# A change to a kernel

A Trainium2 kernel in raw Bass for eight cores. Each change is traced through the code before it is run; then its result is given, and at the end why.

## The inputs

From the reference program:

~~~python
kernel_name = 'mk_dlrm_tower_d1_rec_r8_1a91f6'
~~~

The reference program's inputs, by name, type and shape, before any split over the cores:

~~~text
dense_ctx: float32 [2048, 16]
ids: int32 [2048, 32]
tbl_0: float32 [1000, 256]
tbl_1: float32 [12500, 256]
tbl_2: float32 [1250, 256]
tbl_3: float32 [12500, 256]
tbl_4: float32 [1000, 256]
tbl_5: float32 [1000, 256]
tbl_6: float32 [1000, 256]
tbl_7: float32 [1000, 256]
tbl_8: float32 [12500, 256]
tbl_9: float32 [1250, 256]
tbl_10: float32 [1000, 256]
tbl_11: float32 [1250, 256]
tbl_12: float32 [1000, 256]
tbl_13: float32 [1250, 256]
tbl_14: float32 [1250, 256]
tbl_15: float32 [12500, 256]
tbl_16: float32 [1250, 256]
tbl_17: float32 [12500, 256]
tbl_18: float32 [1250, 256]
tbl_19: float32 [1250, 256]
tbl_20: float32 [12500, 256]
tbl_21: float32 [1000, 256]
tbl_22: float32 [12500, 256]
tbl_23: float32 [12500, 256]
tbl_24: float32 [1250, 256]
tbl_25: float32 [1000, 256]
tbl_26: float32 [1250, 256]
tbl_27: float32 [1250, 256]
tbl_28: float32 [1250, 256]
tbl_29: float32 [1000, 256]
tbl_30: float32 [1000, 256]
tbl_31: float32 [1000, 256]
W_top1: float32 [512, 512]
b_top1: float32 [512]
W_top2: float32 [512, 256]
b_top2: float32 [256]
W_top3: float32 [256, 1]
~~~

## The kernel

This version passes the check below.

~~~python
from contextlib import ExitStack
import concourse.bass as bass
from concourse import mybir
from concourse.alu_op_type import AluOpType as ALU
NCORES = 8
P = 128
NFIELD = 32
NDIM = 256
NCHUNK = NDIM // P
NDENSE = 16
NSLOT = P // NFIELD
NPAIR = NFIELD * (NFIELD - 1) // 2
NCLASS = 2
NROW = NFIELD // NCLASS
SKEW = NFIELD + NCLASS
RUN = SKEW // 2
NPICK = P
SIZES = (16, 16, 16, 8, 8)
PARTS = ((0, 1), (2,), (3,), (4,))
UNIT = 2
SINGLES = 2
ROUND = 4
RING = 16
AHEAD = 5
LOAD_BEHIND = (1, 5, 9, 13, 17, 21, 25, 29)
NHID = (4, 512, 256)
BATCH_BEFORE_DOTS = {"pick": 2}
BATCH_AFTER_DOTS = {"turn": 0, "features": 4}
LATE_BATCH_BEFORE_DOTS = {"pick": 2, "features": 7}
LATE_BATCH_AFTER_DOTS = {"turn": 0}
PART_BEFORE_DOTS = {"score": 12}
PART_AFTER_DOTS = {"layer1a": 4, "layer1b": 6, "flip": 8, "layer2": 10, "layer3": 14}
TILED_BEFORE_DOTS = {"score": 10}
TILED_AFTER_DOTS = {"layer1a": 4, "layer1b": 4, "flip": 6, "layer2": 8, "layer3": 12}
def pair_rows():
    rows = []
    for start in range(0, (NPAIR + NDENSE) // NCLASS, NPICK):
        for a in range(NCLASS):
            for feature in range(start, start + NPICK):
                n, k = divmod(feature, RUN)
                row, field = divmod(SKEW * n + k + 1, NFIELD)
                i, j = sorted((NCLASS * row + a, field))
                rows.append(NPAIR + n if i == j else i * (NFIELD - 1) - i * (i - 1) // 2 + j - i - 1)
    return rows
def batches():
    return [(sum(SIZES[:b]), n) for b, n in enumerate(SIZES)]
def part_ranges():
    starts = [first for first, n in batches()]
    return [(starts[p[0]], sum(SIZES[b] for b in p)) for p in PARTS]
def plan(ngroup):
    sizes = [UNIT] * ((ngroup - SINGLES) // UNIT) + [1] * SINGLES
    units = [(sum(sizes[:u]), n) for u, n in enumerate(sizes)]
    rounds = [(first, ROUND) for first in range(0, ngroup - ROUND, ROUND)] + [(ngroup - ROUND, ROUND // 2), (ngroup - ROUND // 2, ROUND // 2)]
    ends = [first + n for first, n in batches()]
    part_ends = [first + n for first, n in part_ranges()]
    last, last_part = len(ends) - 1, len(part_ends) - 1
    def stages_at(unit, of_batch, of_late_batch, of_part, of_tiled_part):
        first, n = unit
        at = [(stage, b) for b in range(last)
              for stage, after in (of_batch if b < last - 1 else of_late_batch).items()
              if first < ends[b] + after <= first + n]
        at += [(stage, p) for p in range(last_part - 1)
               for stage, after in (of_part if len(PARTS[p]) > 1 else of_tiled_part).items()
               if first < part_ends[p] + after <= first + n]
        return at
    stages = []
    for u, unit in enumerate(units):
        stages.append(("rows", u))
        stages += stages_at(unit, BATCH_BEFORE_DOTS, LATE_BATCH_BEFORE_DOTS, PART_BEFORE_DOTS,
                            TILED_BEFORE_DOTS)
        stages += [("dots", w) for w in (u - 1, u) if w >= 0 and (sum(units[w]) in ends) == (w == u)]
        stages += stages_at(unit, BATCH_AFTER_DOTS, LATE_BATCH_AFTER_DOTS, PART_AFTER_DOTS,
                            TILED_AFTER_DOTS)
    stages.append(("finish", last_part))
    return units, rounds, stages
def dlrm_tower(nc, early, basis, table, consts, out):
    fp32 = mybir.dt.float32
    int32 = mybir.dt.int32
    uint32 = mybir.dt.uint32
    ACT = mybir.ActivationFunctionType
    ncap = 1 + len(SIZES) * NROW
    ngroup = early.shape[1] - 1
    units, rounds, stages = plan(ngroup)
    batch = batches()
    nbatch, nunit = len(batch), len(units)
    last = nbatch - 1
    K1, nhid1, nhid2 = NHID
    M1 = nhid1 // P
    NHALF = K1 // NCLASS
    assert NHALF == 2 and NROW == NDENSE
    part = part_ranges()
    npart = len(part)
    last_part = npart - 1
    part_of = {b: p for p, of in enumerate(PARTS) for b in of}
    samples = [n * NSLOT for first, n in part]
    tiles = [P // n for n in samples]
    outs1 = [nhid1 // t for t in tiles]
    outs2 = [nhid2 // t for t in tiles]
    assert all(n * t == P for n, t in zip(samples, tiles))
    NXP = 2
    HALF_ROWS = NROW // NHALF
    unit_of_end = {first + n: u for u, (first, n) in enumerate(units)}
    round_ending = {unit_of_end[first + n]: r for r, (first, n) in enumerate(rounds)}
    round_of = {g: r for r, (first, n) in enumerate(rounds) for g in range(first, first + n)}
    dense_round = len(rounds) - 1
    batch_of = {g: b for b, (first, n) in enumerate(batch) for g in range(first, first + n)}
    ctx = ExitStack()
    with ctx:
        def sb(name, shape, dt=fp32):
            return ctx.enter_context(nc.sbuf_tensor(name, shape, dt))
        def pb(name, shape):
            return ctx.enter_context(nc.psum_tensor(name, shape, fp32))
        def sem(name):
            return ctx.enter_context(nc.semaphore(name))
        early_sb = sb("early_sb", [P, ngroup + 1], int32)
        basis_sb = sb("basis_sb", [P, P + ncap])
        places_sb = early_sb[:, 0:ngroup + 1]
        ident = basis_sb[:, 0:P]
        cap_dense = basis_sb[:, P:]
        row_of = sb("row_of", [P, ngroup], int32)
        rows = sb("rows", [P, ngroup, NDIM])
        rows_t = sb("rows_t", [P, RING, NCHUNK, P])
        dots = [sb(f"dots{b}", [P, NROW, NFIELD]) for b in range(nbatch)]
        square = [sb(f"square{b}", [P, 1 + NROW * SKEW]) for b in range(nbatch)]
        feat = sb("feat", [P, nbatch, NROW * RUN])
        consts_sb = sb("consts_sb", list(consts.shape))
        small_sizes = sorted({n for n in samples if n < P})
        widths = [M1, nhid2, nhid2, K1 * nhid1, M1 * nhid2]
        for n in small_sizes:
            widths += [nhid1 * n // P, nhid2 * n // P, nhid2 * n // P, n]
        starts = [sum(widths[:i]) for i in range(len(widths) + 1)]
        fields = [consts_sb[:, left:right] for left, right in zip(starts, starts[1:])]
        bias1_t, bias2, weight3, w1_flat, w2_flat = fields[0:5]
        small_parts = {n: fields[5 + 4 * i:9 + 4 * i] for i, n in enumerate(small_sizes)}
        w1_sb = w1_flat.rearrange("p (k n) -> p k n", n=nhid1)
        w2_sb = w2_flat.rearrange("p (k n) -> p k n", n=nhid2)
        feat_t = sb("feat_t", [P, K1, ngroup * NSLOT])
        sum1 = [sb(f"sum1_{p}", [P, outs1[p]]) for p in range(npart)]
        hid1 = [sb(f"hid1_{p}", [P, outs1[p]]) for p in range(npart)]
        weighed = [sb(f"weighed{p}", [P, outs2[p]]) for p in range(npart)]
        part_score = sb("part_score", [P, npart])
        y_row = sb("y_row", [1, ngroup * NSLOT])
        xp = [pb(f"xp{i}", [P, UNIT, NCHUNK, P]) for i in range(NXP)]
        gp = [pb(f"gp{i}", [P, ROUND * P]) for i in range(2)]
        mlp = [pb(f"mlp{i}", [P, nhid1]) for i in range(4)]
        early_loaded = sem("early_loaded")
        basis_loaded = sem("basis_loaded")
        consts_loaded = sem("consts_loaded")
        row_of_ready = sem("row_of_ready")
        gathered = [sem(f"gathered{g}") for g in range(ngroup)]
        transposed = sem("transposed")
        rows_t_act = sem("rows_t_act")
        rows_t_dve = sem("rows_t_dve")
        multiplied = sem("multiplied")
        dots_act = sem("dots_act")
        dots_dve = sem("dots_dve")
        turned = sem("turned")
        feat_ready = sem("feat_ready")
        first_ready = sem("first_ready")
        feat_transposed = sem("feat_transposed")
        feat_t_ready = sem("feat_t_ready")
        layer1_done = sem("layer1_done")
        sum1_ready = sem("sum1_ready")
        flipped = sem("flipped")
        hid1_ready = sem("hid1_ready")
        layer2_done = sem("layer2_done")
        part_score_ready = sem("part_score_ready")
        layer3_done = sem("layer3_done")
        y_ready = sem("y_ready")
        y_stored = sem("y_stored")
        def features_psum(b, h):
            return (xp[0][:, 0, 0, :], mlp[3][:, 0:P])[h] if b == last else mlp[1 + 2 * h][:, 0:P]
        def layer1_psum(p):
            return gp[0][:, 0:outs1[p]] if p == last_part else mlp[0][:, 0:outs1[p]]
        def flip_psum(p):
            return xp[0][:, 0, 0, 0:outs1[p]] if p == last_part else mlp[1][:, 0:outs1[p]]
        def layer2_psum(p):
            return xp[1][:, 0, 0, 0:outs2[p]] if p == last_part else mlp[2][:, 0:outs2[p]]
        def layer3_psum(p):
            return gp[1][0:1, 0:samples[p]] if p == last_part else mlp[3][0:1, 0:samples[p]]
        def sample_range(first, n):
            return slice(first * NSLOT, (first + n) * NSLOT)
        def rows_t_taken(engine, u):
            if u % 2 == 0:
                engine.wait_ge(rows_t_act, u // 2 + 1)
            else:
                engine.wait_ge(rows_t_dve, u // 2 + 1)
        def rows_t_at(u):
            first, n = units[u]
            return rows_t[:, first % RING:first % RING + n, :, :]
        def round_dots(r, slot):
            q = slice(NFIELD * slot, NFIELD * (slot + 1))
            first, n = rounds[r]
            b = batch_of[first]
            start = first - batch[b][0]
            block = gp[r % 2][q, 0:n * P].rearrange("p (g f) -> p g f", f=P)[:, :, q]
            return dots[b][q, start:start + n, :], block
        def dense_dots():
            first, n = rounds[dense_round]
            start = first - batch[last][0]
            return (dots[last][:, start:start + n, :],
                    gp[dense_round % 2][:, 0:n * NFIELD].rearrange("p (g f) -> p g f", f=NFIELD))
        def rounds_upto(b):
            return sum(batch_of[first] <= b for first, n in rounds)
        def y_place(p):
            return y_row[0:1, sample_range(*part[p])]
        block = ctx.enter_context(nc.Block())
        @block.sync
        def _(sp):
            sp.dma_start(early_sb[:, :], early).then_inc(early_loaded, 16)
            sp.dma_start(basis_sb[:, :], basis).then_inc(basis_loaded, 16)
            for i, g in enumerate(LOAD_BEHIND):
                part = slice(i * P // len(LOAD_BEHIND), (i + 1) * P // len(LOAD_BEHIND))
                sp.wait_ge(gathered[g], 16)
                sp.dma_start(consts_sb[part, :], consts[part, :]).then_inc(consts_loaded, 16)
            sp.wait_ge(y_ready, npart)
            sp.dma_start(out.rearrange("b w -> w b"), y_row[:, :]).then_inc(y_stored, 16)
            sp.wait_ge(y_stored, 16)
        @block.gpsimd
        def _(pool):
            pool.wait_ge(early_loaded, 16)
            for g in range(ngroup):
                nc.gpsimd.tensor_tensor(row_of[:, g:g + 1], places_sb[:, g:g + 1], places_sb[:, ngroup:],
                                        ALU.add).then_inc(row_of_ready, 1)
                pool.wait_ge(row_of_ready, g + 1)
                if g >= AHEAD:
                    pool.wait_ge(transposed, g - AHEAD + 1)
                pool.indirect_dma_start(
                    out=rows[:, g, :], out_offset=None, in_=table[:, :],
                    in_offset=bass.IndirectOffsetOnAxis(ap=row_of[:, g:g + 1].bitcast(uint32), axis=0),
                ).then_inc(gathered[g], 16)
        @block.tensor
        def _(pe):
            def transpose_rows(u):
                first, n = units[u]
                if u >= NXP:
                    rows_t_taken(pe, u - NXP)
                for h in range(n):
                    pe.wait_ge(gathered[first + h], 16)
                    for c in range(NCHUNK):
                        done = nc.tensor.transpose(xp[u % NXP][:, h, c, :], rows[:, first + h, c * P:(c + 1) * P],
                                                   ident[:, :])
                    done.then_inc(transposed, 1)
            def multiply_rows(u):
                first, n = units[u]
                rows_t_taken(pe, u)
                r = round_of[first]
                start = rounds[r][0]
                if first == start and r >= 2:
                    pe.wait_ge(dots_act, r - 1)
                    pe.wait_ge(dots_dve, r - 1)
                for g in range(first, first + n):
                    step = NFIELD if r == dense_round else P
                    for c in range(NCHUNK):
                        for q in range(0, P, step):
                            x = rows_t[:, g % RING, c, q:q + step]
                            at = (g - start) * NFIELD if r == dense_round else (g - start) * P + q
                            done = nc.tensor.matmul(gp[r % 2][q:q + step, at:at + step], x, x,
                                                    start=(c == 0), stop=(c == NCHUNK - 1))
                if u in round_ending:
                    done.then_inc(multiplied, 1)
            def transpose_features(b, h):
                pe.wait_ge(feat_ready, b * NHALF + h + 1)
                pe.wait_ge(first_ready, b * NHALF + h + 1)
                if h == 0 and b > 0:
                    pe.wait_ge(feat_t_ready, b * NHALF)
                if h == 0 and b < last and part_of[b] > 0:
                    pe.wait_ge(y_ready, part_of[b])
                nc.tensor.transpose(features_psum(b, h), feat[:, b, h * NPICK:(h + 1) * NPICK],
                                    ident[:, :]).then_inc(feat_transposed, 1)
            def layer1_chunk(p, k):
                if k % NCLASS == 0:
                    pe.wait_ge(feat_t_ready, PARTS[p][-1] * NHALF + k // NCLASS + 1)
                n = samples[p]
                for j in range(tiles[p]):
                    done = nc.tensor.matmul(layer1_psum(p)[j * n:(j + 1) * n, :], feat_t[:, k, sample_range(*part[p])],
                                            w1_sb[:, k, j * outs1[p]:(j + 1) * outs1[p]],
                                            start=(k == 0), stop=(k == K1 - 1))
                if k == K1 - 1:
                    done.then_inc(layer1_done, 1)
            def flip(p):
                pe.wait_ge(sum1_ready, p + 1)
                for c in range(outs1[p] // P):
                    at = slice(c * P, (c + 1) * P)
                    done = nc.tensor.transpose(flip_psum(p)[:, at], sum1[p][:, at], ident[:, :])
                done.then_inc(flipped, 1)
            def layer2_bias(p):
                n = samples[p]
                for j in range(tiles[p]):
                    q = j * n
                    nc.tensor.matmul(layer2_psum(p)[q:q + n, :], ident[:, q:q + 1].broadcast_to([P, n]),
                                     bias2 if n == P else small_parts[n][1], start=True, stop=False)
            def layer2_chunks(p, chunks):
                n = samples[p]
                if 0 in chunks:
                    pe.wait_ge(hid1_ready, p + 1)
                for k in chunks:
                    had, c = divmod(k, M1 // tiles[p])
                    for j in range(tiles[p]):
                        done = nc.tensor.matmul(layer2_psum(p)[j * n:(j + 1) * n, :],
                                                hid1[p][:, c * P + had * n:c * P + (had + 1) * n],
                                                w2_sb[:, k, j * outs2[p]:(j + 1) * outs2[p]],
                                                start=False, stop=(k == M1 - 1))
                if M1 - 1 in chunks:
                    done.then_inc(layer2_done, 1)
            def layer3(p):
                pe.wait_ge(part_score_ready, p + 1)
                n = samples[p]
                nc.tensor.matmul(layer3_psum(p), part_score[:, p:p + 1], ident[:, :] if n == P else small_parts[n][3],
                                 start=True, stop=True).then_inc(layer3_done, 1)
            def finish(p):
                before = p - 1
                for k in range(K1):
                    layer1_chunk(before, k)
                for h in range(NHALF):
                    transpose_features(last, h)
                flip(before)
                for k in range(K1):
                    layer1_chunk(p, k)
                layer2_bias(before)
                layer2_chunks(before, range(0, M1 // 2))
                flip(p)
                layer2_bias(p)
                layer2_chunks(before, range(M1 // 2, M1))
                layer2_chunks(p, range(M1))
                layer3(before)
                layer3(p)
            pe.wait_ge(basis_loaded, 16)
            for stage, at in stages:
                if stage == "rows":
                    transpose_rows(at)
                elif stage == "dots":
                    multiply_rows(at)
                elif stage == "features":
                    for h in range(NHALF):
                        transpose_features(at, h)
                elif stage == "layer1a":
                    if at == 0:
                        pe.wait_ge(consts_loaded, 16 * len(LOAD_BEHIND))
                    for k in range(0, K1 // 2):
                        layer1_chunk(at, k)
                elif stage == "layer1b":
                    for k in range(K1 // 2, K1):
                        layer1_chunk(at, k)
                elif stage == "flip":
                    flip(at)
                elif stage == "layer2":
                    layer2_bias(at)
                    layer2_chunks(at, range(M1))
                elif stage == "layer3":
                    layer3(at)
                elif stage == "finish":
                    finish(at)
        @block.scalar
        def _(act):
            def take_rows_t(u):
                if u % 2 == 0:
                    n = units[u][1]
                    act.wait_ge(transposed, sum(units[u]))
                    nc.scalar.copy(rows_t_at(u), xp[u % NXP][:, 0:n, :, :]).then_inc(rows_t_act, 1)
            def take_dots(u):
                if u in round_ending:
                    r = round_ending[u]
                    if r == dense_round:
                        return
                    act.wait_ge(multiplied, r + 1)
                    for slot in (0, 1):
                        done = nc.scalar.copy(*round_dots(r, slot))
                    done.then_inc(dots_act, 1)
            def pick(b):
                skewed = square[b][:, 2:2 + (NROW - 1) * SKEW].rearrange("p (r s) -> p r s", s=SKEW)
                run = feat[:, b, :].rearrange("p (r k) -> p r k", k=RUN)
                for h in range(NHALF):
                    act.wait_ge(turned, b * NHALF + h + 1)
                    r = slice(h * HALF_ROWS, min((h + 1) * HALF_ROWS, NROW - 1))
                    nc.scalar.copy(run[:, r, 1:], skewed[:, r, 0:RUN - 1]).then_inc(feat_ready, 1)
            def take_flip(p):
                act.wait_ge(flipped, p + 1)
                if samples[p] == P:
                    for c in range(M1):
                        at = slice(c * P, (c + 1) * P)
                        done = nc.scalar.activation(hid1[p][:, at], flip_psum(p)[:, at], ACT.Relu,
                                                    bias=bias1_t[:, c:c + 1])
                else:
                    done = nc.scalar.activation(hid1[p][:, :], flip_psum(p), ACT.Relu)
                done.then_inc(hid1_ready, 1)
            def take_layer3(p):
                act.wait_ge(layer3_done, p + 1)
                nc.scalar.copy(y_place(p), layer3_psum(p)).then_inc(y_ready, 1)
            def finish(p):
                pick(last)
                take_flip(p - 1)
                take_flip(p)
                take_layer3(p - 1)
                take_layer3(p)
            for stage, at in stages:
                if stage == "rows":
                    take_rows_t(at)
                elif stage == "dots":
                    take_dots(at)
                elif stage == "pick":
                    pick(at)
                elif stage == "flip":
                    take_flip(at)
                elif stage == "layer3":
                    take_layer3(at)
                elif stage == "finish":
                    finish(at)
        @block.vector
        def _(dve):
            def take_rows_t(u):
                if u % 2 == 1:
                    n = units[u][1]
                    dve.wait_ge(transposed, sum(units[u]))
                    nc.vector.tensor_copy(rows_t_at(u), xp[u % NXP][:, 0:n, :, :]).then_inc(rows_t_dve, 1)
            def take_dots(u):
                if u in round_ending:
                    r = round_ending[u]
                    dve.wait_ge(multiplied, r + 1)
                    if r == dense_round:
                        done = nc.vector.tensor_copy(*dense_dots())
                    else:
                        for slot in (2, 3):
                            done = nc.vector.tensor_copy(*round_dots(r, slot))
                    done.then_inc(dots_dve, 1)
            def turn(b):
                dve.wait_ge(dots_act, rounds_upto(b) - (b == last))
                dve.wait_ge(dots_dve, rounds_upto(b))
                if b == 0:
                    dve.wait_ge(basis_loaded, 16)
                for h in range(NHALF):
                    i = slice(h * NFIELD // NHALF, (h + 1) * NFIELD // NHALF)
                    nc.vector.transpose(
                        square[b][:, i.start * NROW:i.stop * NROW].rearrange("p (i g) -> p i g", g=NROW),
                        dots[b][:, :, i].rearrange("p g i -> p i g")).then_inc(turned, 1)
                skewed = square[b][:, 1:].rearrange("p (r s) -> p r s", s=SKEW)
                run = feat[:, b, :].rearrange("p (r k) -> p r k", k=RUN)
                for h in range(NHALF):
                    dve.wait_ge(turned, b * NHALF + h + 1)
                    r = slice(h * HALF_ROWS, (h + 1) * HALF_ROWS)
                    at = 1 + b * NROW
                    nc.vector.scalar_tensor_tensor(run[:, r, 0], skewed[:, r, 0], cap_dense[:, 0:1],
                                                   cap_dense[:, at + r.start:at + r.stop],
                                                   ALU.min, ALU.add).then_inc(first_ready, 1)
            def take_features(b, h):
                n = batch[b][1]
                dve.wait_ge(feat_transposed, b * NHALF + h + 1)
                mine = feat_t[:, h * NCLASS:(h + 1) * NCLASS, sample_range(*batch[b])]
                every = features_psum(b, h).rearrange("p (s a g) -> p a s g", a=NCLASS, g=NROW)
                nc.vector.tensor_copy(mine.rearrange("p a (s g) -> p a s g", g=n),
                                      every[:, :, :, 0:n]).then_inc(feat_t_ready, 1)
            def take_layer1(p):
                dve.wait_ge(layer1_done, p + 1)
                if samples[p] == P:
                    done = nc.vector.tensor_copy(sum1[p][:, :], layer1_psum(p))
                else:
                    done = nc.vector.tensor_tensor(sum1[p][:, :], layer1_psum(p), small_parts[samples[p]][0], ALU.add)
                done.then_inc(sum1_ready, 1)
            def take_score(p):
                dve.wait_ge(layer2_done, p + 1)
                nc.vector.scalar_tensor_tensor(weighed[p][:, :], layer2_psum(p), 0.0,
                                               weight3 if samples[p] == P else small_parts[samples[p]][2],
                                               ALU.max, ALU.mult,
                                               accum_out=part_score[:, p:p + 1]).then_inc(part_score_ready, 1)
            def finish(p):
                turn(last)
                take_layer1(p - 1)
                for h in range(NHALF):
                    take_features(last, h)
                take_layer1(p)
                take_score(p - 1)
                take_score(p)
            for b, (first, n) in enumerate(batch):
                if n < NROW:
                    nc.vector.memset(dots[b][:, n:, :], 0.0)
            for stage, at in stages:
                if stage == "rows":
                    take_rows_t(at)
                elif stage == "dots":
                    take_dots(at)
                elif stage == "turn":
                    turn(at)
                elif stage == "features":
                    for h in range(NHALF):
                        take_features(at, h)
                elif stage == "layer1b":
                    take_layer1(at)
                elif stage == "score":
                    take_score(at)
                elif stage == "finish":
                    finish(at)
def kernel(**inputs):
    import numpy as np
    import concourse.bacc as bacc
    from concourse.bass_utils import run_bass_kernel_spmd
    x = {name: np.asarray(a) for name, a in inputs.items()}
    tables = [x[f"tbl_{n}"] for n in range(NFIELD)]
    samples = x["ids"].shape[0] // NCORES
    groups = batches()
    starts = np.cumsum([0] + [t.shape[0] for t in tables[:-1]]).astype(np.int32)
    def by_partition(a):
        return np.ascontiguousarray(a.reshape(-1, P, a.shape[1]).transpose(1, 0, 2))
    b1, b2, w3 = x["b_top1"], x["b_top2"], x["W_top3"]
    small = [b1.reshape(-1, P).T, np.tile(b2.reshape(1, -1), (P, 1)), np.tile(w3.reshape(1, -1), (P, 1))]
    tiled = []
    for s in sorted({n * NSLOT for first, n in part_ranges() if n * NSLOT < P}):
        tiles = P // s
        tiled += [np.repeat(a.reshape(tiles, -1), s, axis=0) for a in (b1, b2, w3)]
        tiled.append(np.tile(np.eye(s, dtype=np.float32), (tiles, 1)))
    table = np.concatenate(tables, axis=0)
    shared = [np.concatenate(small, axis=1).astype(np.float32)]
    shared += [by_partition(a).reshape(P, -1) for a in (x["W_top1"][pair_rows()], x["W_top2"])]
    eye = np.eye(P, dtype=np.float32)
    in_maps = []
    for c in range(NCORES):
        ids, dense = [], np.zeros((NSLOT, NCLASS, NROW, 1 + len(groups) * NDENSE), np.float32)
        dense[:, 0, :, 0] = np.finfo(np.float32).max
        for b, (first, n) in enumerate(groups):
            own = slice(c * samples + first * NSLOT, c * samples + (first + n) * NSLOT)
            ids.append(x["ids"][own].reshape(NSLOT, n, NFIELD).transpose(0, 2, 1).reshape(P, n))
            dense[:, 1, 0:n, 1 + b * NDENSE:1 + (b + 1) * NDENSE] = x["dense_ctx"][own].reshape(NSLOT, n, NDENSE)
        places = np.concatenate(ids + [np.tile(starts, NSLOT)[:, None]], axis=1)
        in_maps.append({"early": places, "table": table,
                        "basis": np.concatenate([eye, dense.reshape(P, -1)], axis=1),
                        "consts": np.concatenate([*shared, *tiled], axis=1)})
    nc = bacc.Bacc("TRN2", target_bir_lowering=False, num_devices=NCORES)
    aps = {name: nc.dram_tensor(name, a.shape, mybir.dt.from_np(a.dtype), kind="ExternalInput").ap()
           for name, a in in_maps[0].items()}
    out = nc.dram_tensor("y", (samples, 1), mybir.dt.float32, kind="ExternalOutput").ap()
    dlrm_tower(nc, aps["early"], aps["basis"], aps["table"], aps["consts"], out)
    r = run_bass_kernel_spmd(nc, in_maps, core_ids=list(range(NCORES)))
    return np.concatenate([r.results[c]["y"] for c in range(NCORES)], axis=0)
~~~

## The check

Each version is built for the chip and then run in the instruction-level simulator with its race detector on. The run must end, and the outputs must be finite and agree with the reference within bounds. A version can fail by a data race, a semaphore race, a deadlock, NaN or inf, wrong values, a read of memory that it has not written, or a refusal by the build. The simulator fills memory that was never written with NaN and refuses most reads of bytes that still belong to an earlier tile.

## Change 1, to the kernel above

~~~diff
--- before.py
+++ after.py
@@ -10,6 +10,7 @@
 NDENSE = 16
 NSLOT = P // NFIELD
 NPAIR = NFIELD * (NFIELD - 1) // 2
+PAIR = 2 * NFIELD
 NCLASS = 2
 NROW = NFIELD // NCLASS
 SKEW = NFIELD + NCLASS
@@ -50,7 +51,7 @@
 def plan(ngroup):
     sizes = [UNIT] * ((ngroup - SINGLES) // UNIT) + [1] * SINGLES
     units = [(sum(sizes[:u]), n) for u, n in enumerate(sizes)]
-    rounds = [(first, ROUND) for first in range(0, ngroup - ROUND, ROUND)] + [(ngroup - ROUND, ROUND // 2), (ngroup - ROUND // 2, ROUND // 2)]
+    rounds = [(first, ROUND) for first in range(0, ngroup - ROUND, ROUND)] + [(ngroup - ROUND, ROUND)]
     ends = [first + n for first, n in batches()]
     part_ends = [first + n for first, n in part_ranges()]
     last, last_part = len(ends) - 1, len(part_ends) - 1
@@ -220,11 +221,11 @@
         def _(pool):
             pool.wait_ge(early_loaded, 16)
             for g in range(ngroup):
+                if g >= AHEAD:
+                    pool.wait_ge(transposed, g - AHEAD + 1)
                 nc.gpsimd.tensor_tensor(row_of[:, g:g + 1], places_sb[:, g:g + 1], places_sb[:, ngroup:],
                                         ALU.add).then_inc(row_of_ready, 1)
                 pool.wait_ge(row_of_ready, g + 1)
-                if g >= AHEAD:
-                    pool.wait_ge(transposed, g - AHEAD + 1)
                 pool.indirect_dma_start(
                     out=rows[:, g, :], out_offset=None, in_=table[:, :],
                     in_offset=bass.IndirectOffsetOnAxis(ap=row_of[:, g:g + 1].bitcast(uint32), axis=0),
@@ -250,8 +251,10 @@
                     pe.wait_ge(dots_act, r - 1)
                     pe.wait_ge(dots_dve, r - 1)
                 for g in range(first, first + n):
-                    step = NFIELD if r == dense_round else P
+                    step = NFIELD if r == dense_round else PAIR if batch_of[g] == last else P
                     for c in range(NCHUNK):
+                        if g == ngroup - 1 and c > 0:
+                            pe.wait_ge(rows_t_dve, nunit // 2 + 1)
                         for q in range(0, P, step):
                             x = rows_t[:, g % RING, c, q:q + step]
                             at = (g - start) * NFIELD if r == dense_round else (g - start) * P + q
@@ -354,7 +357,10 @@
         @block.scalar
         def _(act):
             def take_rows_t(u):
-                if u % 2 == 0:
+                if u == nunit - 1:
+                    act.wait_ge(transposed, ngroup)
+                    nc.scalar.copy(rows_t_at(u)[:, :, 0, :], xp[u % NXP][:, 0:1, 0, :]).then_inc(rows_t_act, 1)
+                elif u % 2 == 0:
                     n = units[u][1]
                     act.wait_ge(transposed, sum(units[u]))
                     nc.scalar.copy(rows_t_at(u), xp[u % NXP][:, 0:n, :, :]).then_inc(rows_t_act, 1)
@@ -409,7 +415,10 @@
         @block.vector
         def _(dve):
             def take_rows_t(u):
-                if u % 2 == 1:
+                if u == nunit - 1:
+                    dve.wait_ge(transposed, ngroup)
+                    nc.vector.tensor_copy(rows_t_at(u)[:, :, 1, :], xp[u % NXP][:, 0:1, 1, :]).then_inc(rows_t_dve, 1)
+                elif u % 2 == 1:
                     n = units[u][1]
                     dve.wait_ge(transposed, sum(units[u]))
                     nc.vector.tensor_copy(rows_t_at(u), xp[u % NXP][:, 0:n, :, :]).then_inc(rows_t_dve, 1)
~~~

### Trace

1. The diff, hunk by hunk:
 - `PAIR = 2 * NFIELD` is a new constant, 64.
 - `plan`: the last two rounds of two groups become one round `(ngroup - ROUND, ROUND)`. This touches `rounds`, `dense_round`, the parity of `gp` and the counts on `multiplied`, `dots_act` and `dots_dve`.
 - Pool: the wait on `transposed` moves above the index add.
 - `multiply_rows`: the step becomes 64 for non-dense groups of the last batch, and a wait on `rows_t_dve` is added for the last group's chunk 1.
 - ScalarE `take_rows_t`: the last unit copies chunk 0 only.
 - VectorE `take_rows_t`: the last unit copies chunk 1 and increments `rows_t_dve`.

2. Sizes. The batches start at 0, 16, 32, 48 and 56, so `ngroup` is 64. The units are 31 of two groups plus (62,1) and (63,1), so `nunit` is 33 and the last unit is u=32, even. The rounds are (0,4) to (56,4), fifteen of them, plus (60,4). There are 16 rounds, and `dense_round` is 15 in `gp[1]` (before it was 16 in `gp[0]`).

3. Does each round still get one `multiplied` increment? Round ends 4, 8, ..., 60, 64 map through `unit_of_end` to units 1, 3, ..., 29, 32. Unit 30 (60,2) and unit 31 (62,1) no longer end a round. `multiplied` reaches 16 at unit 32, and VectorE waits `r + 1` = 16. ScalarE returns for r=15 and last waits for 15. The counts agree.

4. Can dense round 15 overwrite `gp[1]` too early? At unit 30, `first == start` (60), so PE waits `dots_act` and `dots_dve` for 14, meaning rounds 0 to 13 are taken. Round 13 was the previous user of `gp[1]`. Units 31 and 32 continue the round. Safe.

5. Dense layout. `at = (g - start) * NFIELD` gives 0, 32, 64, 96, and q gives quadrants 0, 32, 64, 96. For each g, chunk 0 starts in all four quadrants and chunk 1 then accumulates. The next g's start clears bits, not data, so a finished group keeps its sum. `dense_dots` reads `gp[1][:, 0:128]` as [128, 4, 32] into `dots[4][:, 4:8, :]`. Every element read was written.

6. Round 14 with step 64. For groups 56 to 59, q is 0 and 64. The output is `gp[0][q:q+64, at:at+64]` with `at = (g-56)*128 + q`. `round_dots` reads slot 0 at partitions 0:32, columns 0:32; slot 1 at 32:64 in both; slot 2 at 64:96; slot 3 at 96:128. All lie inside the two 64 by 64 blocks. The off-diagonal blocks are not read. Output starts 0 and 64 match column tile positions, as in `layer1_chunk` with 64 samples.

7. `turn(last)`. `rounds_upto(4)` is 16, so it waits `dots_act` for 15 and `dots_dve` for 16. ScalarE increments for rounds 0 to 14, 15 times; VectorE 16 times. Earlier batches wait for 4, 8, 12 and 14. No wait is unreachable here.

8. Are the tail uses of `gp` still ordered after the swapped parity? `layer1_psum(4)` is `gp[0]`, last read by the copies of round 14. PE waits `feat_t_ready` for 9, which VectorE gives after `turn(last)` has seen both dots counts. `layer3_psum(4)` is `gp[1]`, read by VectorE's dense copy before that same turn. Ordered.

9. Pool. For g=5 the wait is `transposed` ≥ 1; for g=63 it is ≥ 59. The index add and the gather still follow on one queue, and `row_of_ready` still guards the gather's index. Transposing unit 29 (58,59) needs gathers that depend on counts up to 55 only, so no cycle appears.

10. Semaphores of the last unit. `rows_t_act` gets 17 increments, from even units 0 to 32. `rows_t_dve` gets 16 from odd units plus one, 17. `rows_t_taken(pe, 32)` waits `rows_t_act` for 17. The new `nunit // 2 + 1` is 17, and it is met at g=63, c=1. In the stage list both engines reach `("rows", 32)` before the dots of unit 32, and both need `transposed` ≥ 64, which PE gives in `transpose_rows(32)`. That needs only `rows_t_act` ≥ 16 from unit 30. No deadlock, and each semaphore has a single incrementing engine.

11. Writes into `rows_t`. Group 63 uses ring slot 15, last holding group 47. ScalarE writes chunk 0 and VectorE chunk 1, which are disjoint bytes. Group 47's matmuls precede the transpose of group 63 on PE, and MATMULs complete in program order. PE reads chunk 0 after the first wait and chunk 1 after the second. The copies are [128, 1, 128] on both sides, so shapes agree.

12. Reads of `xp[0]` by the two copies. `xp[i]` is [128, 2, 2, 128] fp32, 2048 bytes per partition, one bank. Unit 32 has `u % NXP` = 0. ScalarE reads `xp[0][:, 0:1, 0, :]`, bytes 0 to 511, and VectorE reads `xp[0][:, 0:1, 1, :]`, bytes 512 to 1023, both on all 128 partitions. Does anything order them? ScalarE has only `act.wait_ge(transposed, ngroup)`; VectorE has only `dve.wait_ge(transposed, ngroup)`. Neither waits on the other's semaphore, and one increment releases both.

13. The Trainium skill's PSUM page says two engines on one bank and quadrant collide, that disjoint columns do not help, and that a ScalarE read against a VectorE read is included; colliding reads return wrong data. Here all four quadrants are shared. Elsewhere the concurrent copies split quadrants: `round_dots` gives slots 0, 1 to ScalarE and 2, 3 to VectorE, and the dense round is read by VectorE alone. The suspicion stays open: no line orders the pair.

14. Could PE then write `xp[0]` under a reader? `features_psum(4, 0)` is in `xp[0]`, and PE has already waited for both 17s. That closes.

15. Weighing. Rounds, layouts, counts and buffer reuse hold. The one fault is the unordered pair of reads of the `xp[0]` bank at unit 32, released by the same increment. It is a bank conflict without any byte overlap and without a write, so a detector that looks only at overlapping bytes would let it through. The forecast is a PSUM bank conflict, with real uncertainty over whether read against read is reported.

Verdict before the run: it fails with a data race (chance of passing: 46 in 100).

### Result

The version failed with a data race.

~~~text
PsumBankConflict: PSUM bank conflict (core 0): Activation READ(xp0) and the earlier DVE READ(xp0) both use PSUM bank 0, partitions 0-31, and nothing orders them: the earlier instruction is DVE instruction #77 and engine Activation is only synchronized with DVE instructions through #71.
Prior Instruction I-1330 : DVE TensorCopy wait:S[transposed]>=64 out=[dt.float32@rows_t_set+3968:[[4096, 128], [1, 128]]] in=[dt.float32@xp0_set+128:[[512, 128], [1, 128]]]  update:S[rows_t_dve]++1
Current Instruction I-1178 : ACT TensorCopy wait:S[transposed]>=64 out=[dt.float32@rows_t_set+3840:[[4096, 128], [1, 128]]] in=[dt.float32@xp0_set:[[512, 128], [1, 128]]]  update:S[rows_t_act]++1
~~~

## Trying a fix

Steps 12 and 13 found it: `xp0` is `xp[0]`, offsets 0 and 128 are its chunks 0 and 1, and both copies wait only `transposed` >= 64. An order or separate banks would repair it; placing chunk 1 in `xp[1]`, after unit 31's copy, keeps both halves free to run together.

~~~diff
--- before.py
+++ after.py
@@ -237,8 +237,11 @@
                 if u >= NXP:
                     rows_t_taken(pe, u - NXP)
+                if u == nunit - 1:
+                    rows_t_taken(pe, u - 1)
                 for h in range(n):
                     pe.wait_ge(gathered[first + h], 16)
                     for c in range(NCHUNK):
-                        done = nc.tensor.transpose(xp[u % NXP][:, h, c, :], rows[:, first + h, c * P:(c + 1) * P],
+                        bank = (u + c) % NXP if u == nunit - 1 else u % NXP
+                        done = nc.tensor.transpose(xp[bank][:, h, c, :], rows[:, first + h, c * P:(c + 1) * P],
                                                    ident[:, :])
                     done.then_inc(transposed, 1)
@@ -418,5 +421,5 @@
                 if u == nunit - 1:
                     dve.wait_ge(transposed, ngroup)
-                    nc.vector.tensor_copy(rows_t_at(u)[:, :, 1, :], xp[u % NXP][:, 0:1, 1, :]).then_inc(rows_t_dve, 1)
+                    nc.vector.tensor_copy(rows_t_at(u)[:, :, 1, :], xp[(u + 1) % NXP][:, 0:1, 1, :]).then_inc(rows_t_dve, 1)
                 elif u % 2 == 1:
                     n = units[u][1]
~~~

At unit 32 ScalarE reads only `xp[0]` and VectorE only `xp[1]`. PE's new wait is `rows_t_dve` >= 16, which unit 31 supplies from `transposed` >= 63, so it closes no cycle. PE already waits for both 17s before the final layers reuse these banks. The increment counts are unchanged. The remaining risk is a second fault in the merged dense round or the 64-wide matmuls, whose counts and layouts recount correctly. Chance of passing: 91 in 100.

The patched version passed the check.

The run confirms that the pair no longer conflicts and that no further fault shows; the patched version was not run on a chip. Separate banks cure the fault and keep the two-engine split. It gives up an overlap: PE's new wait stands before chunk 0 as well, so both transposes of unit 32 follow unit 31's copy, though chunk 1 alone reuses `xp[1]`. No run tested that wait alone.

## Why change 1 failed

Two engines may not be in one PSUM bank and quadrant at once, even as readers of disjoint columns. The rule comes from the Trainium skill's PSUM page and the message. Unit 32 is even, so before the change ScalarE alone read both chunks. A chip would likely be harmed: that page reports `PSUM_COLLISION`, mostly with wrong data, for such reads; this pair was not run on a chip.

The trace in hindsight. Steps 12 and 13 decided it. Step 3 is false where it says "Unit 30 (60,2) and unit 31 (62,1) no longer end a round": the earlier rounds ended at 62 and 64, so only unit 30 lost its ending; unit 31 ends at 63 and never had one. Step 8 misnumbers the part: `last_part` is 3, so `layer1_psum(4)` and `layer3_psum(4)` should read `layer1_psum(3)` and `layer3_psum(3)`; its ordering argument holds for those. Step 10 says "That needs only `rows_t_act` ≥ 16 from unit 30"; `transpose_rows(32)` also waits for `gathered[63]`, whose gather needs `transposed` at 59, so no cycle follows. The patched version adds `rows_t_dve` at 16 to what it needs. The open doubt of step 15, whether two reads are reported, is settled: they are. The counts 16, 17 and 33 hold.

To carry over. When two engines access PSUM, as when one tile's evacuation is split between ScalarE and VectorE, check whether both accesses share a bank and quadrant and, if so, whether waits order them, since disjoint columns do not separate them, even for reads.
